# A change to a kernel

A Trainium2 kernel in raw Bass. Each change is traced through the code before it is run; then its result is given, and at the end why.

## The inputs

From the reference program:

~~~python
kernel_name = 'mk_flamingo_gated_d1_seqx_r8_c1d5ba'
~~~

The reference program's inputs, by name, type and shape:

~~~text
x: float32 [16, 128, 128]
ctx_768: float32 [16, 77, 96]
g_xattn: float32 [1]
g_ffn: float32 [1]
L0_xattn_Wq: float32 [128, 128]
L0_xattn_bq: float32 [128]
L0_xattn_Wkv: float32 [256, 96]
L0_xattn_bkv: float32 [256]
L0_xattn_Wo: float32 [128, 128]
L0_xattn_bo: float32 [128]
L0_ffn_Wg: float32 [4, 128, 4]
L0_ffn_bg: float32 [4, 4]
L0_ffn_W1: float32 [4, 128, 512]
L0_ffn_b1: float32 [4, 512]
L0_ffn_W2: float32 [4, 512, 128]
L0_ffn_b2: float32 [4, 128]
~~~

## The kernel

This version passes the check below. Parts that the changes do not touch are left out, as marked.

~~~python
from contextlib import ExitStack
import concourse.bass as bass
from concourse import mybir
P = 128
F32 = mybir.dt.float32
F32R = mybir.dt.float32r
ALU = mybir.AluOpType
ACT = mybir.ActivationFunctionType
AX = mybir.AxisListType
EPS = 1e-5
def flamingo_gated_block(
    nc: bass.Bass,
    x: bass.AP,
    ctx_in: bass.AP,
    g_xattn: bass.AP,
    g_ffn: bass.AP,
    Wq: bass.AP,
    bq: bass.AP,
    Wkv: bass.AP,
    bkv: bass.AP,
    Wo: bass.AP,
    bo: bass.AP,
# ... lines 23 to 29 left out
):
    B, L, D = x.shape
    M, C = ctx_in.shape[1:]
    ROUNDS, _, E = Wg.shape
    F = W1.shape[2]
    H = 16
    DH = D // H
    SCALE = float(DH) ** -0.5
    HQ = 32 // DH
    NQ = P // 32
    VW = DH + 2
    HS = 3
    PT = -(-H * M // P)
    N = B * L
    CH = 512
    NC = N // CH
    TC = CH // P
    NF = F // P
    BG = B // TC
    STEPS = ROUNDS * NC
    HM = HQ * M
    GATE_OPS = 11
    assert L == P and D == P and H == HQ * NQ and N % CH == 0 and F == NF * P and B % TC == 0
    tiles = [min(P, H * M - P * c) for c in range(PT)]
    head0 = [min(P * c // M, H - HS) for c in range(PT)]
    assert all((P * c + n - 1) // M < h + HS for c, (n, h) in enumerate(zip(tiles, head0)))
    TG = [(0, 4), (4, 8), (8, PT)]
    assert M <= P and C <= P and TC * M <= CH and F == CH and NF == 4 and STEPS == B
    with ExitStack() as stack:
        def sb(name, shape, dt=F32):
            return stack.enter_context(nc.sbuf_tensor(name, shape, dt))
        def sem(name):
            return stack.enter_context(nc.semaphore(name))
        ps = stack.enter_context(nc.psum_tensor("ps", [P, 8, CH], F32))
# ... lines 64 to 66 left out
        before = sb("before", [P, E, E])
        after = sb("after", [P, E, E])
# ... lines 69 to 71 left out
        NCOL = E * NF + E + 2
        rows_in = sb("rows_in", [NCOL, P])
        cols = sb("cols", [P, NCOL])
# ... lines 75 to 101 left out
        xn = sb("xn", [P, B, D])
        qT = sb("qT", [P, N])
        kT = sb("kT", [P, B * M])
        q_hi = sb("q_hi", [P, L], F32R)
        q_lo = sb("q_lo", [P, L], F32R)
        k_f = sb("k_f", [P, HQ, M])
        k_hi = sb("k_hi", [P, HQ * M], F32R)
        k_lo = sb("k_lo", [P, HQ * M], F32R)
        row_head = sb("row_head", [P, PT, H])
        v_st = sb("v_st", [P, PT, HS * VW])
        shifted = sb("shifted", [P, NQ, HM])
        prob = sb("prob", [P, H * M])
        probT = sb("probT", [P, PT, L])
# ... lines 115 to 117 left out
        oT_sb = sb("oT_sb", [P, L])
        cur = sb("cur", [P, N])
        xnT = cur
        x_hi = sb("x_hi", [P, CH], F32R)
        x_lo = sb("x_lo", [P, CH], F32R)
        cwb_sb = sb("cwb_sb", [P, 2, CH])
        contrib = sb("contrib", [P, 2, CH])
        lga = sb("lga", [P, TC, E])
        lg = sb("lg", [P, TC, E])
        beat_ge = sb("beat_ge", [P, TC, E, E])
# ... lines 128 to 137 left out
        def early(name, shape, dt=F32):
            return attention.enter_context(nc.sbuf_tensor(name, shape, dt))
# ... lines 140 to 144 left out
        v_blk = early("v_blk", [P, PT, B, HS * VW])
        ctx_sb = early("ctx_sb", [M, B, C])
        ctxT = early("ctxT", [C, B * M])
        attention.close()
        g_sb = sb("g_sb", [P, NF, CH])
        h_hi = sb("h_hi", [P, 2, NF, CH], F32R)
        h_lo = sb("h_lo", [P, 2, NF, CH], F32R)
        x_in = [sem(f"x_in{c}") for c in range(BG)]
# ... lines 153 to 172 left out
        pre_mm = sem("pre_mm")
        pre_act = sem("pre_act")
        pre_dve = sem("pre_dve")
        k_stage = sem("k_stage")
        v_stage = sem("v_stage")
        v_split = sem("v_split")
        pick_ready = sem("pick_ready")
        w_hi = sem("w_hi")
        q_stage = sem("q_stage")
        w_split = sem("w_split")
        scores_done = sem("scores_done")
        mx_done = sem("mx_done")
        sub_done = sem("sub_done")
        exp_done = sem("exp_done")
        pt_done = sem("pt_done")
        pt_moved = sem("pt_moved")
        pv_done = sem("pv_done")
# ... lines 190 to 194 left out
        x1_done = sem("x1_done")
# ... lines 196 to 217 left out
        SC = 0
        TB = 4
        OB = ps[:, 6, 0:H * VW]
        OT = ps[:, 7, 0:L]
        AO = ps[:, 7, L:L + D]
        YB = 4
        CWB = ps[:, 6, :]
        LG = ps[:, 7, 0:TC * ROUNDS * 2 * E]
        LG_N = ROUNDS * 2 * E
        WS = E * F // B
        J_W, J_CTX, J_K, J_V = 0, 1, 1 + BG, 1 + 2 * BG
        J_XN, J_Q = 1 + 3 * BG, 1 + 4 * BG
        J_VF = 1 + 5 * BG
        JOBS = J_VF + PT
        on_dve = [J_V <= j < J_XN or J_VF <= j for j in range(JOBS)]
        NG = len(TG)
        def moved(eng, j):
            n = sum(d == on_dve[j] for d in on_dve[:j + 1])
            eng.wait_ge(pre_dve if on_dve[j] else pre_act, n)
        def bank(j):
            return ps[:, j % 8, :]
        COLS = bank(J_CTX)[:, TC * M:TC * M + NCOL]
# ... lines 240 to 264 left out
        def _(pool):
            nc.gpsimd.memset(ident[:, :], 0.0).then_inc(c_zero, 1)
            nc.gpsimd.memset(head_at[:, :, :], 1.0).then_inc(c_zero, 1)
            nc.gpsimd.memset(before[:, :, :], 1.0).then_inc(c_zero, 1)
            nc.gpsimd.memset(after[:, :, :], 1.0).then_inc(c_zero, 1)
            nc.gpsimd.memset(minus_half[:, :], -0.5).then_inc(c_zero, 1)
            nc.gpsimd.memset(pick_f[:, :, :], 0.0).then_inc(c_zero, 1)
            nc.gpsimd.memset(row_head[:, :, :], 1.0).then_inc(c_zero, 1)
            pool.wait_ge(c_zero, 7)
            nc.gpsimd.affine_select(out=ident[:, :], in_=ident[:, :], compare_op=ALU.not_equal, fill=1.0,
                                    base=0, pattern=[[-1, P]], channel_multiplier=1).then_inc(c_ready, 1)
            nc.gpsimd.affine_select(out=head_at[:, :, :], in_=head_at[:, :, :], compare_op=ALU.is_ge, fill=0.0,
                                    base=0, pattern=[[-32, NQ], [-DH, HQ]],
                                    channel_multiplier=1).then_inc(c_mask, 1)
            pool.wait_ge(c_mask, 1)
            nc.gpsimd.affine_select(out=head_at[:, :, :], in_=head_at[:, :, :], compare_op=ALU.is_ge, fill=0.0,
                                    base=DH - 1, pattern=[[32, NQ], [DH, HQ]],
# ... lines 282 to 288 left out
            nc.gpsimd.affine_select(out=row_head[:, :, :], in_=row_head[:, :, :], compare_op=ALU.is_ge, fill=0.0,
                                    base=0, pattern=[[P, PT], [-M, H]], channel_multiplier=1).then_inc(c_mask, 1)
            pool.wait_ge(c_mask, 2)
            nc.gpsimd.affine_select(out=row_head[:, :, :], in_=row_head[:, :, :], compare_op=ALU.is_ge, fill=0.0,
                                    base=M - 1, pattern=[[-P, PT], [M, H]], channel_multiplier=-1).then_inc(c_ready, 1)
            def rstd_of(n):
                pool.wait_ge(mv_ready, B * n)
                nc.gpsimd.tensor_scalar(veps[:, :], mv[:, :, 1], EPS, None, ALU.add).then_inc(veps_ready, 1)
                pool.wait_ge(veps_ready, n)
                nc.gpsimd.tensor_tensor(rstd[:, :], veps[:, :], minus_half[:, :], ALU.pow).then_inc(rstd_ready, 1)
            rstd_of(1)
            headm = head_mask[:, :].unsqueeze(2).to_broadcast([P, HQ, M])
            def stage_k(b):
                pool.wait_ge(scores_done, b)
                pool.wait_ge(k_stage, 3 * b)
                kb = kT[:, bass.ds(b * M, M)].unsqueeze(1).to_broadcast([P, HQ, M])
                nc.gpsimd.tensor_tensor(k_f[:, :, :], kb, headm, ALU.mult).then_inc(k_stage, 1)
                nc.gpsimd.tensor_tensor(k_hi[:, :].rearrange("p (h m) -> p h m", m=M), kb, headm,
                                        ALU.mult).then_inc(k_stage, 1)
                pool.wait_ge(k_stage, 3 * b + 2)
                nc.gpsimd.tensor_tensor(k_lo[:, :], k_f[:, :, :].rearrange("p h m -> p (h m)"), k_hi[:, :].bitcast(F32),
                                        ALU.subtract).then_inc(k_stage, 1)
            def stage_v(b):
                pool.wait_ge(pv_done, NG * b + NG)
                nc.gpsimd.tensor_copy(v_st[:, :, :], v_blk[:, :, bass.ds(b, 1), :]
                                      .rearrange("p c b v -> p c (b v)")).then_inc(v_stage, 1)
            def split_w(b):
                s = bass.ds(b * WS, WS)
                pool.wait_ge(w_hi, 2 * b + 2)
                nc.gpsimd.tensor_tensor(w1_lo[:, s], w1_in[:, s], w1_hi[:, s].bitcast(F32),
                                        ALU.subtract).then_inc(w_split, 1)
                nc.gpsimd.tensor_tensor(w2_lo[:, s], w2_in[:, s], w2_hi[:, s].bitcast(F32),
                                        ALU.subtract).then_inc(w_split, 1)
            pool.wait_ge(headmask_ready, 1)
            moved(pool, J_K + BG - 1)
            stage_k(0)
            pool.wait_ge(tg_ready, 1)
            pool.wait_ge(small_ld, 16 * 3)
            nc.gpsimd.tensor_scalar(bo_row[:, :], bo_row[:, :], tgates[:, 0:1], None,
                                    ALU.mult).then_inc(xres_step, 1)
            pool.wait_ge(xres_step, 1)
            for c in range(BG):
                pool.wait_ge(x_in[c], 16)
            nc.gpsimd.tensor_tensor(xres[:, :, :], x_sb[:, :, :],
                                    bo_row[:, :].unsqueeze(1).to_broadcast([P, B, D]),
                                    ALU.add).then_inc(xres_step, 1)
            pool.wait_ge(moe_ld, 16 * 3)
            moved(pool, JOBS - 1)
            stage_k(1)
            with pool.Fori(0, B - 2) as b:
                stage_v(b)
                split_w(b)
                stage_k(b + 2)
            for b in (B - 2, B - 1):
                stage_v(b)
                split_w(b)
            rstd_of(2)
            UNITS = STEPS * E
            share_v = contrib[:, :, :].rearrange("p s n -> p (s n)")
            with pool.Fori(0, UNITS) as u:
                pool.wait_ge(y_read, u + 3)
                pool.wait_ge(cur_ready, u + B)
                cc = cur[:, bass.ds(((u // E) % NC) * CH, CH)]
                nc.gpsimd.tensor_tensor(cc, cc, share_v[:, bass.ds((u % 2) * CH, CH)],
                                        ALU.add).then_inc(cur_ready, 1)
        @block.scalar
        def _(act):
            act.dma_start(ctx_sb[:, :, :], ctx_in.rearrange("b m c -> m b c")).then_inc(ctx_ld, 16)
            act.dma_start(gates[:, 0:1], g_xattn.rearrange("(o a) -> o a", o=1).to_broadcast([P, 1])).then_inc(gates_ld, 16)
            act.dma_start(gates[:, 1:2], g_ffn.rearrange("(o a) -> o a", o=1).to_broadcast([P, 1])).then_inc(gates_ld, 16)
            act.dma_start(rows_in[0:E * NF, :], b1.rearrange("e (k p) -> (e k) p", p=P)).then_inc(rows_ld, 16)
            act.dma_start(rows_in[E * NF:E * NF + E, :], b2).then_inc(rows_ld, 16)
            act.dma_start(rows_in[NCOL - 2:NCOL - 1, :], bq.unsqueeze(0)).then_inc(rows_ld, 16)
            act.dma_start(rows_in[NCOL - 1:NCOL, :].rearrange("o (h d) -> o h d", h=H),
                          bkv_v[0].unsqueeze(0)).then_inc(rows_ld, 16)
            act.dma_start(bv_row[:, :].rearrange("p (h d) -> p h d", h=H),
                          bkv_v[1].unsqueeze(0).to_broadcast([P, H, DH])).then_inc(small_ld, 16)
            act.dma_start(bo_row[:, :], bo.unsqueeze(0).to_broadcast([P, D])).then_inc(small_ld, 16)
            act.dma_start(bg_row[:, :], bg.rearrange("r e -> (r e)").unsqueeze(0)
                          .to_broadcast([P, ROUNDS * E])).then_inc(small_ld, 16)
            act.sem_inc(gelu_done, NF)
            act.sem_inc(pt_moved, NG)
# ... lines 371 to 376 left out
            nc.scalar.activation(wT[0:C, 1:3, :], bank(J_W)[0:C, P:3 * P].rearrange("p (a b) -> p a b", a=2), ACT.Copy)
            nc.scalar.activation(wT[:, 3, :], bank(J_W)[:, 3 * P:4 * P], ACT.Copy).then_inc(pre_act, 1)
            act.wait_ge(pre_mm, J_CTX + 1)
            nc.scalar.activation(cols[:, :], COLS, ACT.Copy).then_inc(cols_ready, 1)
            act.wait_ge(cols_ready, 1)
            for c in range(BG):
                act.wait_ge(pre_mm, J_CTX + c + 1)
                nc.scalar.activation(ctxT[:, TC * M * c:TC * M * (c + 1)], bank(J_CTX + c)[0:C, 0:TC * M],
                                     ACT.Copy).then_inc(pre_act, 1)
            for c in range(BG):
                act.wait_ge(pre_mm, J_K + c + 1)
# ... lines 388 to 390 left out
            nc.scalar.activation(pick[:, :], pick_f[:, :, :].rearrange("m h n -> m (h n)"),
                                 ACT.Copy).then_inc(pick_ready, 1)
            for c in range(BG):
                act.wait_ge(pre_mm, J_XN + c + 1)
                nc.scalar.activation(xnT[:, CH * c:CH * (c + 1)], bank(J_XN + c), ACT.Copy).then_inc(pre_act, 1)
            for c in range(BG):
                act.wait_ge(pre_mm, J_Q + c + 1)
                nc.scalar.activation(qT[:, CH * c:CH * (c + 1)], bank(J_Q + c),
                                     ACT.Identity, bias=bq_c[:, 0:1]).then_inc(pre_act, 1)
            def move_pt(b, g):
                first, end = TG[g]
                act.wait_ge(pt_done, NG * b + g + 1)
                act.wait_ge(pv_done, NG * b + g + 1)
                nc.scalar.activation(probT[:, first:end, :], ps[:, TB + g % 2, 0:(end - first) * L]
                                     .rearrange("p (c l) -> p c l", l=L), ACT.Copy).then_inc(pt_moved, 1)
            def move_oT(b):
                act.wait_ge(oT_done, b + 1)
                nc.scalar.activation(oT_sb[:, :], OT, ACT.Copy).then_inc(oT_moved, 1)
            def split_w(b):
                w = bass.ds(b * WS, WS)
                nc.scalar.activation(w1_hi[:, w], w1_in[:, w], ACT.Copy).then_inc(w_hi, 1)
                nc.scalar.activation(w2_hi[:, w], w2_in[:, w], ACT.Copy).then_inc(w_hi, 1)
            def attend(b, first=False):
                act.wait_ge(sub_done, b + 1)
                if not first:
                    act.wait_ge(pt_done, NG * b)
                nc.scalar.activation(prob[:, :], shifted[:, :, :].rearrange("p q n -> p (q n)"), ACT.Exp,
                                     scale=SCALE).then_inc(exp_done, 1)
                if not first:
                    move_oT(b - 1)
                split_w(b)
                for g in range(NG):
                    move_pt(b, g)
            act.wait_ge(moe_ld, 16 * 3)
            attend(0, first=True)
            with act.Fori(1, B) as b:
                attend(b)
            move_oT(B - 1)
            for c in range(NC):
                act.wait_ge(curT_done, c + 1)
                nc.scalar.activation(cur[:, CH * c:CH * (c + 1)], ps[:, 4 + c, :], ACT.Copy).then_inc(cur_ready, TC)
            def gelu(n, e, k):
                act.wait_ge(w1_done, n + 1)
                act.wait_ge(lo_done, n + 1)
                nc.scalar.activation(g_sb[:, k, :], ps[:, k, :], ACT.Gelu_apprx_tanh,
                                     bias=b1_c[:, e * NF + k:e * NF + k + 1]).then_inc(gelu_done, 1)
            def high(n, u, e, k):
                act.wait_ge(gelu_done, n + NF + 1)
                act.wait_ge(y_done, u + 1)
                nc.scalar.activation(h_hi[:, e % 2, k, :], g_sb[:, k, :], ACT.Copy).then_inc(hi_act, 1)
            def hidden(u, e, gate=None):
                n = u * NF
                gelu(n, e, 0)
                gelu(n + 1, e, 1)
                high(n + 1, u, e, 1)
                if gate is not None:
                    act.wait_ge(gate_step, GATE_OPS * (gate + 1))
                    nc.scalar.activation(th[:, :, :], half_d[:, :, :], ACT.Tanh).then_inc(th_done, 1)
                gelu(n + 2, e, 2)
                gelu(n + 3, e, 3)
                high(n + 3, u, e, 3)
            def move_cwb(u, e):
                act.wait_ge(cwb_done, u + 1)
                act.wait_ge(y_read, u + 1)
                nc.scalar.activation(cwb_sb[:, e % 2, :], CWB, ACT.Copy).then_inc(cwb_moved, 1)
            hidden(0, 0, gate=0)
            with act.Fori(0, STEPS - 1) as i:
# ... lines 458 to 467 left out
        def _(dve):
            dve.sem_inc(lo_done, NF)
            dve.sem_inc(y_read, 2)
            nc.vector.memset(vaug[:, :, :, DH:VW], 1.0).then_inc(ones_ready, 1)
            nc.vector.memset(v_blk[:, PT - 1, :, :], 0.0).then_inc(ones_ready, 1)
            def aggregate():
                for b in range(B):
                    last = nc.vector.bn_aggr(mv[:, b, :], stats[:, b, :])
                    last.then_inc(mv_ready, 1)
            def normalise(src, n):
                dve.wait_ge(rstd_ready, n)
                for b in range(B):
                    nc.vector.tensor_scalar(xn[:, b, :], src[:, b, :], mv[:, b, 0:1], rstd[:, b:b + 1],
                                            ALU.subtract, ALU.mult).then_inc(xn_ready, 1)
            def stage_q(b):
                dve.wait_ge(scores_done, b)
                qb = qT[:, bass.ds(b * L, L)]
                nc.vector.tensor_copy(q_hi[:, :], qb).then_inc(q_stage, 1)
                dve.wait_ge(q_stage, 2 * b + 1)
                nc.vector.tensor_tensor(q_lo[:, :], qb, q_hi[:, :].bitcast(F32), ALU.subtract).then_inc(q_stage, 1)
            for b in range(B):
                if b % TC == 0:
                    dve.wait_ge(x_in[b // TC], 16)
# ... lines 491 to 505 left out
            dve.wait_ge(ones_ready, 2)
            dve.wait_ge(pre_dve, BG)
            nc.vector.tensor_copy(v_hi[:, :, :, :], vaug[:, :, :, :]).then_inc(v_split, 1)
            dve.wait_ge(v_split, 1)
            nc.vector.tensor_tensor(v_lo[:, :, :, :], vaug[:, :, :, :], v_hi[:, :, :, :].bitcast(F32),
                                    ALU.subtract).then_inc(v_split, 1)
            for c in range(PT):
                n, h = tiles[c], head0[c]
# ... lines 514 to 516 left out
                    bank(J_VF + c)[0:n, 0:B * HS * VW].rearrange("p (b h v) -> p b h v", b=B, v=VW),
                    row_head[0:n, c, h:h + HS].unsqueeze(1).unsqueeze(3).to_broadcast([n, B, HS, VW]),
                    ALU.mult).then_inc(pre_dve, 1)
            moved(dve, J_Q)
            stage_q(0)
            dve.wait_ge(moe_ld, 16 * 3)
            nc.vector.tensor_copy(wg_s[:, :, 0, :], wg_in[:, :, :]).then_inc(wg_split, 1)
            dve.wait_ge(wg_split, 1)
            nc.vector.tensor_tensor(wg_s[:, :, 1, :], wg_in[:, :, :], wg_s[:, :, 0, :].bitcast(F32),
                                    ALU.subtract).then_inc(wg_split, 1)
            s_all = ps[:, SC:SC + NQ, 0:HM].rearrange("p q (h m) -> p q h m", m=M)
            mx_v = mx[:, :].rearrange("p (q h) -> p q h", q=NQ)
            o_v = OB.rearrange("p (h v) -> p h v", v=VW)
            def find_max(b):
                dve.wait_ge(scores_done, b + 1)
                nc.vector.tensor_reduce(mx_v, s_all, AX.X, ALU.max).then_inc(mx_done, 1)
            def subtract_max(b):
                dve.wait_ge(mx_done, b + 1)
                dve.wait_ge(exp_done, b)
                nc.vector.tensor_tensor(shifted[:, :, :].rearrange("p q (h m) -> p q h m", m=M), s_all,
                                        mx_v.unsqueeze(3).to_broadcast([P, NQ, HQ, M]),
                                        ALU.subtract).then_inc(sub_done, 1)
            def normalise_o(b):
                dve.wait_ge(pv_done, NG * b + 2 * NG)
                nc.vector.reciprocal(rden[:, :], o_v[:, :, DH]).then_inc(rden_done, 1)
                dve.wait_ge(rden_done, b + 1)
                nc.vector.tensor_tensor(o_n[:, :].rearrange("p (h d) -> p h d", h=H), o_v[:, :, 0:DH],
                                        rden[:, :].unsqueeze(2).to_broadcast([P, H, DH]),
                                        ALU.mult).then_inc(on_done, 1)
            def add_residual(b):
                row = bass.ds(b * D, D)
                dve.wait_ge(wo_done, b + 1)
                nc.vector.scalar_tensor_tensor(out=x1_sb[:, :, :].rearrange("p b d -> p (b d)")[:, row], in0=AO,
                                               scalar=tgates[:, 0:1],
                                               in1=xres[:, :, :].rearrange("p b d -> p (b d)")[:, row],
                                               op0=ALU.mult, op1=ALU.add).then_inc(x1_done, 1)
            def attend(b, stage=True):
                normalise_o(b - 1)
                if stage:
                    stage_q(b + 2)
                find_max(b + 1)
                add_residual(b - 1)
                subtract_max(b + 1)
            moved(dve, JOBS - 1)
            dve.wait_ge(xres_step, 2)
            find_max(0)
            stage_q(1)
            subtract_max(0)
            stage_q(2)
            find_max(1)
            subtract_max(1)
            with dve.Fori(1, B - 2) as b:
                attend(b)
            attend(B - 2, stage=False)
            for b in (B - 2, B - 1):
                normalise_o(b)
                add_residual(b)
            dve.wait_ge(x1_done, B)
            for b in range(B):
                nc.vector.bn_stats(stats[:, b, :], x1_sb[:, b, :]).then_inc(bn_step, 1)
# ... lines 577 to 580 left out
            def split_x(i):
                cc = cur[:, bass.ds((i % NC) * CH, CH)]
                dve.wait_ge(cur_ready, TC * i + TC)
                dve.wait_ge(w1_done, E * NF * i)
                nc.vector.tensor_copy(x_hi[:, :], cc).then_inc(x_hi_done, 1)
                dve.wait_ge(x_hi_done, i + 1)
                nc.vector.tensor_tensor(x_lo[:, :], cc, x_hi[:, :].bitcast(F32), ALU.subtract).then_inc(x_split, 1)
            def lo(n, e, k):
                nc.vector.tensor_tensor(h_lo[:, e % 2, k, :], g_sb[:, k, :],
                                        h_hi[:, e % 2, k, :].bitcast(F32), ALU.subtract).then_inc(lo_done, 1)
            def split_hidden(u, e, pair):
                k = 2 * pair
                n = u * NF + k
                dve.wait_ge(gelu_done, n + NF + 1)
                dve.wait_ge(y_done, u + 1)
                nc.vector.tensor_copy(h_hi[:, e % 2, k, :], g_sb[:, k, :]).then_inc(hi_dve, 1)
                dve.wait_ge(hi_dve, 2 * u + pair + 1)
                lo(n, e, k)
                dve.wait_ge(hi_act, 2 * u + pair + 1)
                lo(n + 1, e, k + 1)
            def share(u, e):
                dve.wait_ge(y_done, u + 3)
                dve.wait_ge(cwb_moved, u + 2)
                dve.wait_ge(cur_ready, B + u - 1)
                nc.vector.scalar_tensor_tensor(out=contrib[:, e % 2, :], in0=ps[:, YB + e % 2, :],
                                               scalar=b2_c[:, e:e + 1], in1=cwb_sb[:, e % 2, :],
                                               op0=ALU.add, op1=ALU.mult).then_inc(y_read, 1)
            def router(i):
                t = [GATE_OPS * i]
                def step(ins):
                    t[0] = t[0] + 1
                    ins.then_inc(gate_step, 1)
                def settle():
                    dve.wait_ge(gate_step, t[0])
# ... lines 615 to 645 left out
            def weights(i):
                dve.wait_ge(th_done, i + 1)
                nc.vector.tensor_scalar(wgt[:, :, :], th[:, :, :], 0.5, 0.5, ALU.mult,
                                        ALU.add).then_inc(wgt_done, 1)
                dve.wait_ge(wgt_done, i + 1)
                dve.wait_ge(cwb_moved, E * i + 1)
                nc.vector.scalar_tensor_tensor(out=cw[:, :, :], in0=rank[:, :, :], scalar=2.0,
                                               in1=wgt[:, :, :], op0=ALU.is_lt, op1=ALU.mult).then_inc(cw_ready, 1)
            def unit(i, e, last=False):
                u = i * E + e
                if e == E - 1 and not last:
                    router(i + 1)
                if not (last and e == E - 1):
                    split_hidden(u + 1, (e + 1) % E, 0)
                    if e == E - 2 and not last:
                        split_x(i + 1)
                    split_hidden(u + 1, (e + 1) % E, 1)
                if e == E - 1 and not last:
                    weights(i + 1)
                share(u, e)
# ... lines 666 to 682 left out
        def _(pe):
# ... lines 684 to 702 left out
            for c in range(BG):
# ... lines 704 to 706 left out
                mm(bank(J_K + c)[:, 0:TC * M], wT[0:C, 1, :], ctxT[:, TC * M * c:TC * M * (c + 1)],
                   start=True, stop=True).then_inc(pre_mm, 1)
            for b in range(B):
                j = J_V + b // TC
# ... lines 711 to 724 left out
            for c in range(BG):
                j = J_Q + c
                moved(pe, j - 8)
                moved(pe, J_XN + c)
                mm(bank(j), wT[:, 0, :], xnT[:, CH * c:CH * (c + 1)], start=True, stop=True).then_inc(pre_mm, 1)
            pe.wait_ge(v_split, 2)
            pe.wait_ge(pick_ready, 1)
# ... lines 732 to 736 left out
                    t = mm(bank(j)[0:n, 0:B * HS * VW].rearrange("p (b x) -> p b x", b=B), pick[:, P * c:P * c + n],
                           v[:, :, h, :].rearrange("m b h v -> m b (h v)"), start=m == 0, stop=m == 1)
                t.then_inc(pre_mm, 1)
            def scores(b):
                pe.wait_ge(q_stage, 2 * b + 2)
                pe.wait_ge(k_stage, 3 * b + 3)
                pe.wait_ge(sub_done, b)
                passes = ((q_hi, k_hi), (q_hi, k_lo), (q_lo, k_hi))
                for n, (qs, ks) in enumerate(passes):
                    for q in range(NQ):
                        rows = slice(32 * q, 32 * q + 32)
                        t = mm(ps[:, SC + q, 0:HM], qs[rows, :], ks[rows, :],
                               start=n == 0, stop=n == len(passes) - 1)
                t.then_inc(scores_done, 1)
            def transpose_probs(b, g):
                pe.wait_ge(exp_done, b + 1)
                pe.wait_ge(pt_moved, NG * b + NG + (1 if g == 2 else 0))
                for k, c in enumerate(range(*TG[g])):
                    t = tr(ps[0:tiles[c], TB + g % 2, k * L:(k + 1) * L], prob[:, P * c:P * c + tiles[c]], ident[:, :])
                t.then_inc(pt_done, 1)
            def weigh_values(b, g):
                pe.wait_ge(pt_moved, NG * b + g + NG + 1)
                if g == 0:
                    pe.wait_ge(v_stage, b + 1)
                    pe.wait_ge(on_done, b)
                for c in range(*TG[g]):
                    n, h = tiles[c], head0[c]
                    t = mm(OB[:, h * VW:(h + HS) * VW], probT[0:n, c, :], v_st[0:n, c, :],
                           start=c == 0, stop=c == PT - 1, skip_group_check=True)
                t.then_inc(pv_done, 1)
            def transpose_o(b):
                pe.wait_ge(on_done, b + 1)
                tr(OT, o_n[:, :], ident[:, :]).then_inc(oT_done, 1)
            def project_o(b):
                pe.wait_ge(oT_moved, b + 1)
                mm(AO, oT_sb[:, :], wT[:, 3, :], start=True, stop=True).then_inc(wo_done, 1)
            def attend(b, first=False, last=False):
                if not last:
                    scores(b + 1)
                if not first:
                    transpose_o(b - 1)
                for g in range(NG):
                    transpose_probs(b, g)
                if not first:
                    project_o(b - 1)
                for g in range(NG):
                    weigh_values(b, g)
            moved(pe, JOBS - 1)
            scores(0)
            attend(0, first=True)
            with pe.Fori(1, B - 1) as b:
                attend(b)
            attend(B - 1, last=True)
            transpose_o(B - 1)
            project_o(B - 1)
            pe.wait_ge(x1_done, B)
            for b in range(B):
                pe.wait_ge(xn_ready, B + b + 1)
                t = tr(ps[:, 4 + b // TC, (b % TC) * L:(b % TC + 1) * L], xn[:, b, :], ident[:, :])
                if b % TC == TC - 1:
                    t.then_inc(curT_done, 1)
            def logits(i):
                pe.wait_ge(x_split, i + 1)
                pe.wait_ge(gate_step, GATE_OPS * i)
                for t in range(TC):
                    o = LG[:, t * LG_N:(t + 1) * LG_N]
                    wg = wg_s[:, :, :, :].rearrange("p r s e -> p (r s e)")
                    mm(o, x_hi[:, t * P:(t + 1) * P], wg, start=True, stop=False)
                    m = mm(o, x_lo[:, t * P:(t + 1) * P], wg, start=False, stop=True)
                m.then_inc(logits_done, 1)
            def up(u, e):
                for k in range(NF):
                    n = u * NF + k
                    w = slice(e * F + k * P, e * F + (k + 1) * P)
                    pe.wait_ge(gelu_done, n + 1)
                    mm(ps[:, k, :], w1_hi[:, w], x_hi[:, :], start=True, stop=False)
                    mm(ps[:, k, :], w1_hi[:, w], x_lo[:, :], start=False, stop=False)
                    mm(ps[:, k, :], w1_lo[:, w], x_hi[:, :], start=False, stop=True).then_inc(w1_done, 1)
            def spread(u, i, e):
                if e == 0:
                    pe.wait_ge(cw_ready, i + 1)
                pe.wait_ge(cwb_moved, u + 1)
                for t in range(TC):
                    m = tr(CWB[:, t * P:(t + 1) * P], cw[:, t, e:e + 1].to_broadcast([P, P]), ident[:, :])
                m.then_inc(cwb_done, 1)
            def down(u, e):
                pe.wait_ge(y_read, u + 1)
                yb = ps[:, YB + e % 2, :]
                for k in range(NF):
                    w = slice((e * NF + k) * D, (e * NF + k + 1) * D)
                    pe.wait_ge(lo_done, u * NF + k + NF + 1)
                    hh, hl = h_hi[:, e % 2, k, :], h_lo[:, e % 2, k, :]
                    mm(yb, w2_hi[:, w], hh, start=k == 0, stop=False)
                    mm(yb, w2_hi[:, w], hl, start=False, stop=False)
                    m = mm(yb, w2_lo[:, w], hh, start=False, stop=k == NF - 1)
                m.then_inc(y_done, 1)
# ... lines 833 to 857 left out
_INS = ["x", "ctx_768", "g_xattn", "g_ffn", "L0_xattn_Wq", "L0_xattn_bq", "L0_xattn_Wkv", "L0_xattn_bkv",
        "L0_xattn_Wo", "L0_xattn_bo", "L0_ffn_Wg", "L0_ffn_bg", "L0_ffn_W1", "L0_ffn_b1", "L0_ffn_W2", "L0_ffn_b2"]
def kernel(**inputs):
# ... lines 861 to 866 left out
    for name in _INS:
        a = _np.ascontiguousarray(inputs[name])
        arrays[f"in_{name}_dram"] = a
        args.append(nc.dram_tensor(f"in_{name}_dram", a.shape, _mybir.dt.from_np(a.dtype), kind="ExternalInput").ap())
    x = inputs["x"]
    args.append(nc.dram_tensor("out_0_dram", x.shape, _mybir.dt.float32, kind="ExternalOutput").ap())
# ... lines 873 to 876 left out
~~~

## The check

Each version is built for the chip and then run in the instruction-level simulator with its race detector on. The run must end, and the outputs must be finite and agree with the reference within bounds. A version can fail by a data race, a semaphore race, a deadlock, NaN or inf, wrong values, a read of memory that it has not written, or a refusal by the build. The simulator fills memory that was never written with NaN and refuses most reads of bytes that still belong to an earlier tile. The race detector takes semaphore waits and drains, with what follows from them, as order. Queue order serves between TensorE's matmuls and transposes, except in the row-tile case below; on another engine it does not order a compute instruction's write after an earlier compute instruction's read, whatever the distance. It also counts as data races, when nothing orders them, two engines on one PSUM bank and 32-partition quadrant, reads included; two matmuls from different row tiles of one tiling mode into one bank and quadrant; and two Pool instructions in which different Q7 cores both read or both write the same 16 partitions, the cores being counted from each operand's start partition. A wait on an engine's compute instruction covers its earlier compute instructions. Most reads of SBUF or PSUM bytes last written under another tensor's name are refused, padding included.

## Change 1, to the kernel above

~~~diff
--- before.py
+++ after.py
@@ -54,6 +54,7 @@
     head0 = [min(P * c // M, H - HS) for c in range(PT)]
     assert all((P * c + n - 1) // M < h + HS for c, (n, h) in enumerate(zip(tiles, head0)))
     TG = [(0, 4), (4, 8), (8, PT)]
+    PVS = [(0, 3), (3, 6), (6, 8), (8, PT)]
     assert M <= P and C <= P and TC * M <= CH and F == CH and NF == 4 and STEPS == B
     with ExitStack() as stack:
         def sb(name, shape, dt=F32):
@@ -102,13 +103,13 @@
         xn = sb("xn", [P, B, D])
         qT = sb("qT", [P, N])
         kT = sb("kT", [P, B * M])
-        q_hi = sb("q_hi", [P, L], F32R)
-        q_lo = sb("q_lo", [P, L], F32R)
+        q_hi = sb("q_hi", [P, 2, NQ, L], F32R)
+        q_lo = sb("q_lo", [P, 2, NQ, L], F32R)
         k_f = sb("k_f", [P, HQ, M])
-        k_hi = sb("k_hi", [P, HQ * M], F32R)
-        k_lo = sb("k_lo", [P, HQ * M], F32R)
+        k_hi = sb("k_hi", [P, 2, HQ * M], F32R)
+        k_lo = sb("k_lo", [P, 2, HQ * M], F32R)
         row_head = sb("row_head", [P, PT, H])
-        v_st = sb("v_st", [P, PT, HS * VW])
+        v_st = sb("v_st", [P, 2, PT, HS * VW])
         shifted = sb("shifted", [P, NQ, HM])
         prob = sb("prob", [P, H * M])
         probT = sb("probT", [P, PT, L])
@@ -118,10 +119,6 @@
         oT_sb = sb("oT_sb", [P, L])
         cur = sb("cur", [P, N])
         xnT = cur
-        x_hi = sb("x_hi", [P, CH], F32R)
-        x_lo = sb("x_lo", [P, CH], F32R)
-        cwb_sb = sb("cwb_sb", [P, 2, CH])
-        contrib = sb("contrib", [P, 2, CH])
         lga = sb("lga", [P, TC, E])
         lg = sb("lg", [P, TC, E])
         beat_ge = sb("beat_ge", [P, TC, E, E])
@@ -146,6 +143,10 @@
         ctx_sb = early("ctx_sb", [M, B, C])
         ctxT = early("ctxT", [C, B * M])
         attention.close()
+        contrib = sb("contrib", [P, 2, CH])
+        cwb_sb = sb("cwb_sb", [P, 2, CH])
+        x_lo = sb("x_lo", [P, CH], F32R)
+        x_hi = sb("x_hi", [P, CH], F32R)
         g_sb = sb("g_sb", [P, NF, CH])
         h_hi = sb("h_hi", [P, 2, NF, CH], F32R)
         h_lo = sb("h_lo", [P, 2, NF, CH], F32R)
@@ -178,7 +179,9 @@
         v_split = sem("v_split")
         pick_ready = sem("pick_ready")
         w_hi = sem("w_hi")
-        q_stage = sem("q_stage")
+        q_zero = sem("q_zero")
+        q_hi_done = sem("q_hi_done")
+        q_lo_done = sem("q_lo_done")
         w_split = sem("w_split")
         scores_done = sem("scores_done")
         mx_done = sem("mx_done")
@@ -298,19 +301,20 @@
                 nc.gpsimd.tensor_tensor(rstd[:, :], veps[:, :], minus_half[:, :], ALU.pow).then_inc(rstd_ready, 1)
             rstd_of(1)
             headm = head_mask[:, :].unsqueeze(2).to_broadcast([P, HQ, M])
-            def stage_k(b):
-                pool.wait_ge(scores_done, b)
+            def stage_k(b, s, first=False):
+                if not first:
+                    pool.wait_ge(scores_done, 2 * b - 2)
                 pool.wait_ge(k_stage, 3 * b)
                 kb = kT[:, bass.ds(b * M, M)].unsqueeze(1).to_broadcast([P, HQ, M])
                 nc.gpsimd.tensor_tensor(k_f[:, :, :], kb, headm, ALU.mult).then_inc(k_stage, 1)
-                nc.gpsimd.tensor_tensor(k_hi[:, :].rearrange("p (h m) -> p h m", m=M), kb, headm,
+                nc.gpsimd.tensor_tensor(k_hi[:, s, :].rearrange("p (h m) -> p h m", m=M), kb, headm,
                                         ALU.mult).then_inc(k_stage, 1)
                 pool.wait_ge(k_stage, 3 * b + 2)
-                nc.gpsimd.tensor_tensor(k_lo[:, :], k_f[:, :, :].rearrange("p h m -> p (h m)"), k_hi[:, :].bitcast(F32),
+                nc.gpsimd.tensor_tensor(k_lo[:, s, :], k_f[:, :, :].rearrange("p h m -> p (h m)"), k_hi[:, s, :].bitcast(F32),
                                         ALU.subtract).then_inc(k_stage, 1)
-            def stage_v(b):
-                pool.wait_ge(pv_done, NG * b + NG)
-                nc.gpsimd.tensor_copy(v_st[:, :, :], v_blk[:, :, bass.ds(b, 1), :]
+            def stage_v(b, s):
+                pool.wait_ge(pv_done, NG * b)
+                nc.gpsimd.tensor_copy(v_st[:, s, :, :], v_blk[:, :, bass.ds(b, 1), :]
                                       .rearrange("p c b v -> p c (b v)")).then_inc(v_stage, 1)
             def split_w(b):
                 s = bass.ds(b * WS, WS)
@@ -321,7 +325,8 @@
                                         ALU.subtract).then_inc(w_split, 1)
             pool.wait_ge(headmask_ready, 1)
             moved(pool, J_K + BG - 1)
-            stage_k(0)
+            stage_k(0, 0, first=True)
+            stage_k(1, 1, first=True)
             pool.wait_ge(tg_ready, 1)
             pool.wait_ge(small_ld, 16 * 3)
             nc.gpsimd.tensor_scalar(bo_row[:, :], bo_row[:, :], tgates[:, 0:1], None,
@@ -334,14 +339,18 @@
                                     ALU.add).then_inc(xres_step, 1)
             pool.wait_ge(moe_ld, 16 * 3)
             moved(pool, JOBS - 1)
-            stage_k(1)
-            with pool.Fori(0, B - 2) as b:
-                stage_v(b)
+            def stage(b, s, last=False):
+                stage_v(b, s)
                 split_w(b)
-                stage_k(b + 2)
-            for b in (B - 2, B - 1):
-                stage_v(b)
-                split_w(b)
+                if not last:
+                    stage_k(b + 2, s)
+            stage(0, 0)
+            stage(1, 1)
+            with pool.Fori(1, B // 2 - 1) as j:
+                stage(2 * j, 0)
+                stage(2 * j + 1, 1)
+            stage(B - 2, 0, last=True)
+            stage(B - 1, 1, last=True)
             rstd_of(2)
             UNITS = STEPS * E
             share_v = contrib[:, :, :].rearrange("p s n -> p (s n)")
@@ -410,21 +419,45 @@
                 w = bass.ds(b * WS, WS)
                 nc.scalar.activation(w1_hi[:, w], w1_in[:, w], ACT.Copy).then_inc(w_hi, 1)
                 nc.scalar.activation(w2_hi[:, w], w2_in[:, w], ACT.Copy).then_inc(w_hi, 1)
-            def attend(b, first=False):
-                act.wait_ge(sub_done, b + 1)
+            def exponentials(b, half, first=False):
+                cols = slice(half * 2 * HM, (half + 1) * 2 * HM)
+                act.wait_ge(sub_done, 2 * b + half + 1)
                 if not first:
                     act.wait_ge(pt_done, NG * b)
-                nc.scalar.activation(prob[:, :], shifted[:, :, :].rearrange("p q n -> p (q n)"), ACT.Exp,
-                                     scale=SCALE).then_inc(exp_done, 1)
+                nc.scalar.activation(prob[:, cols], shifted[:, :, :].rearrange("p q n -> p (q n)")[:, cols],
+                                     ACT.Exp, scale=SCALE).then_inc(exp_done, 1)
+            def stage_q(b, s, first=False):
                 if not first:
-                    move_oT(b - 1)
+                    act.wait_ge(scores_done, 2 * b - 2)
+                for q in range(NQ):
+                    rows = slice(32 * q, 32 * q + 32)
+                    t = nc.scalar.activation(q_hi[rows, s, q, :], qT[rows, bass.ds(b * L, L)], ACT.Copy)
+                t.then_inc(q_hi_done, 1)
+            def attend(b, s, first=False, scores=True, queries=True):
+                if queries:
+                    stage_q(b + 2, s)
                 split_w(b)
                 for g in range(NG):
                     move_pt(b, g)
+                if not first:
+                    move_oT(b - 1)
+                if scores:
+                    exponentials(b + 1, 0)
+                    exponentials(b + 1, 1)
+            moved(act, J_Q + BG - 1)
+            act.wait_ge(q_zero, 2)
+            stage_q(0, 0, first=True)
+            stage_q(1, 1, first=True)
             act.wait_ge(moe_ld, 16 * 3)
-            attend(0, first=True)
-            with act.Fori(1, B) as b:
-                attend(b)
+            exponentials(0, 0, first=True)
+            exponentials(0, 1, first=True)
+            attend(0, 0, first=True)
+            attend(1, 1)
+            with act.Fori(1, B // 2 - 1) as j:
+                attend(2 * j, 0)
+                attend(2 * j + 1, 1)
+            attend(B - 2, 0, queries=False)
+            attend(B - 1, 1, scores=False, queries=False)
             move_oT(B - 1)
             for c in range(NC):
                 act.wait_ge(curT_done, c + 1)
@@ -479,12 +512,15 @@
                 for b in range(B):
                     nc.vector.tensor_scalar(xn[:, b, :], src[:, b, :], mv[:, b, 0:1], rstd[:, b:b + 1],
                                             ALU.subtract, ALU.mult).then_inc(xn_ready, 1)
-            def stage_q(b):
-                dve.wait_ge(scores_done, b)
-                qb = qT[:, bass.ds(b * L, L)]
-                nc.vector.tensor_copy(q_hi[:, :], qb).then_inc(q_stage, 1)
-                dve.wait_ge(q_stage, 2 * b + 1)
-                nc.vector.tensor_tensor(q_lo[:, :], qb, q_hi[:, :].bitcast(F32), ALU.subtract).then_inc(q_stage, 1)
+            nc.vector.memset(q_hi[:, :, :, :].bitcast(F32), 0.0).then_inc(q_zero, 1)
+            nc.vector.memset(q_lo[:, :, :, :].bitcast(F32), 0.0).then_inc(q_zero, 1)
+            def stage_q(b, s):
+                dve.wait_ge(q_hi_done, b + 1)
+                for q in range(NQ):
+                    rows = slice(32 * q, 32 * q + 32)
+                    t = nc.vector.tensor_tensor(q_lo[rows, s, q, :], qT[rows, bass.ds(b * L, L)],
+                                                q_hi[rows, s, q, :].bitcast(F32), ALU.subtract)
+                t.then_inc(q_lo_done, 1)
             for b in range(B):
                 if b % TC == 0:
                     dve.wait_ge(x_in[b // TC], 16)
@@ -517,24 +553,27 @@
                     bank(J_VF + c)[0:n, 0:B * HS * VW].rearrange("p (b h v) -> p b h v", b=B, v=VW),
                     row_head[0:n, c, h:h + HS].unsqueeze(1).unsqueeze(3).to_broadcast([n, B, HS, VW]),
                     ALU.mult).then_inc(pre_dve, 1)
-            moved(dve, J_Q)
-            stage_q(0)
+            moved(dve, J_Q + BG - 1)
+            dve.wait_ge(q_zero, 2)
+            stage_q(0, 0)
+            stage_q(1, 1)
             dve.wait_ge(moe_ld, 16 * 3)
             nc.vector.tensor_copy(wg_s[:, :, 0, :], wg_in[:, :, :]).then_inc(wg_split, 1)
             dve.wait_ge(wg_split, 1)
             nc.vector.tensor_tensor(wg_s[:, :, 1, :], wg_in[:, :, :], wg_s[:, :, 0, :].bitcast(F32),
                                     ALU.subtract).then_inc(wg_split, 1)
-            s_all = ps[:, SC:SC + NQ, 0:HM].rearrange("p q (h m) -> p q h m", m=M)
             mx_v = mx[:, :].rearrange("p (q h) -> p q h", q=NQ)
             o_v = OB.rearrange("p (h v) -> p h v", v=VW)
-            def find_max(b):
-                dve.wait_ge(scores_done, b + 1)
-                nc.vector.tensor_reduce(mx_v, s_all, AX.X, ALU.max).then_inc(mx_done, 1)
-            def subtract_max(b):
-                dve.wait_ge(mx_done, b + 1)
-                dve.wait_ge(exp_done, b)
-                nc.vector.tensor_tensor(shifted[:, :, :].rearrange("p q (h m) -> p q h m", m=M), s_all,
-                                        mx_v.unsqueeze(3).to_broadcast([P, NQ, HQ, M]),
+            def shift(b, half, first=False):
+                two = slice(2 * half, 2 * half + 2)
+                scores = ps[:, SC + 2 * half:SC + 2 * half + 2, 0:HM].rearrange("p q (h m) -> p q h m", m=M)
+                dve.wait_ge(scores_done, 2 * b + half + 1)
+                nc.vector.tensor_reduce(mx_v[:, two, :], scores, AX.X, ALU.max).then_inc(mx_done, 1)
+                dve.wait_ge(mx_done, 2 * b + half + 1)
+                if not first:
+                    dve.wait_ge(exp_done, 2 * b + half - 1)
+                nc.vector.tensor_tensor(shifted[:, two, :].rearrange("p q (h m) -> p q h m", m=M), scores,
+                                        mx_v[:, two, :].unsqueeze(3).to_broadcast([P, 2, HQ, M]),
                                         ALU.subtract).then_inc(sub_done, 1)
             def normalise_o(b):
                 dve.wait_ge(pv_done, NG * b + 2 * NG)
@@ -550,27 +589,30 @@
                                                scalar=tgates[:, 0:1],
                                                in1=xres[:, :, :].rearrange("p b d -> p (b d)")[:, row],
                                                op0=ALU.mult, op1=ALU.add).then_inc(x1_done, 1)
-            def attend(b, stage=True):
-                normalise_o(b - 1)
-                if stage:
-                    stage_q(b + 2)
-                find_max(b + 1)
-                add_residual(b - 1)
-                subtract_max(b + 1)
+            def attend(b, s, scores=True, queries=True, values=True, residual=True):
+                if scores:
+                    shift(b + 1, 0)
+                if values:
+                    normalise_o(b - 1)
+                if scores:
+                    shift(b + 1, 1)
+                if queries:
+                    stage_q(b + 2, s)
+                if residual:
+                    add_residual(b - 2)
             moved(dve, JOBS - 1)
             dve.wait_ge(xres_step, 2)
-            find_max(0)
-            stage_q(1)
-            subtract_max(0)
-            stage_q(2)
-            find_max(1)
-            subtract_max(1)
-            with dve.Fori(1, B - 2) as b:
-                attend(b)
-            attend(B - 2, stage=False)
-            for b in (B - 2, B - 1):
-                normalise_o(b)
-                add_residual(b)
+            shift(0, 0, first=True)
+            shift(0, 1, first=True)
+            attend(0, 0, values=False, residual=False)
+            attend(1, 1, residual=False)
+            with dve.Fori(1, B // 2 - 1) as j:
+                attend(2 * j, 0)
+                attend(2 * j + 1, 1)
+            attend(B - 2, 0, queries=False)
+            attend(B - 1, 1, scores=False, queries=False)
+            attend(B, 0, scores=False, queries=False)
+            add_residual(B - 1)
             dve.wait_ge(x1_done, B)
             for b in range(B):
                 nc.vector.bn_stats(stats[:, b, :], x1_sb[:, b, :]).then_inc(bn_step, 1)
@@ -737,57 +779,68 @@
                     t = mm(bank(j)[0:n, 0:B * HS * VW].rearrange("p (b x) -> p b x", b=B), pick[:, P * c:P * c + n],
                            v[:, :, h, :].rearrange("m b h v -> m b (h v)"), start=m == 0, stop=m == 1)
                 t.then_inc(pre_mm, 1)
-            def scores(b):
-                pe.wait_ge(q_stage, 2 * b + 2)
-                pe.wait_ge(k_stage, 3 * b + 3)
-                pe.wait_ge(sub_done, b)
+            def scores(b, s, q, first=False):
+                if q == 0:
+                    pe.wait_ge(q_lo_done, b + 1)
+                    pe.wait_ge(k_stage, 3 * b + 3)
+                if q % 2 == 0 and not first:
+                    pe.wait_ge(sub_done, 2 * b - 1 + q // 2)
                 passes = ((q_hi, k_hi), (q_hi, k_lo), (q_lo, k_hi))
                 for n, (qs, ks) in enumerate(passes):
-                    for q in range(NQ):
-                        rows = slice(32 * q, 32 * q + 32)
-                        t = mm(ps[:, SC + q, 0:HM], qs[rows, :], ks[rows, :],
-                               start=n == 0, stop=n == len(passes) - 1)
-                t.then_inc(scores_done, 1)
+                    t = mm(ps[:, SC + q, 0:HM], qs[:, s, q, :], ks[:, s, :], start=n == 0, stop=n == len(passes) - 1)
+                if q % 2 == 1:
+                    t.then_inc(scores_done, 1)
             def transpose_probs(b, g):
-                pe.wait_ge(exp_done, b + 1)
+                pe.wait_ge(exp_done, 2 * b + (1 if TG[g][1] * P <= 2 * HM else 2))
                 pe.wait_ge(pt_moved, NG * b + NG + (1 if g == 2 else 0))
                 for k, c in enumerate(range(*TG[g])):
                     t = tr(ps[0:tiles[c], TB + g % 2, k * L:(k + 1) * L], prob[:, P * c:P * c + tiles[c]], ident[:, :])
                 t.then_inc(pt_done, 1)
-            def weigh_values(b, g):
-                pe.wait_ge(pt_moved, NG * b + g + NG + 1)
-                if g == 0:
+            def weigh_values(b, s, first, end):
+                if first == 0:
                     pe.wait_ge(v_stage, b + 1)
                     pe.wait_ge(on_done, b)
-                for c in range(*TG[g]):
+                for c in range(first, end):
+                    for g, tg in enumerate(TG):
+                        if c == tg[0]:
+                            pe.wait_ge(pt_moved, NG * b + g + NG + 1)
                     n, h = tiles[c], head0[c]
-                    t = mm(OB[:, h * VW:(h + HS) * VW], probT[0:n, c, :], v_st[0:n, c, :],
+                    t = mm(OB[:, h * VW:(h + HS) * VW], probT[0:n, c, :], v_st[0:n, s, c, :],
                            start=c == 0, stop=c == PT - 1, skip_group_check=True)
-                t.then_inc(pv_done, 1)
-            def transpose_o(b):
+                    if any(c == tg[1] - 1 for tg in TG):
+                        t.then_inc(pv_done, 1)
+            def transpose_o(b, first=False):
                 pe.wait_ge(on_done, b + 1)
+                if not first:
+                    pe.wait_ge(x1_done, b)
                 tr(OT, o_n[:, :], ident[:, :]).then_inc(oT_done, 1)
             def project_o(b):
                 pe.wait_ge(oT_moved, b + 1)
                 mm(AO, oT_sb[:, :], wT[:, 3, :], start=True, stop=True).then_inc(wo_done, 1)
-            def attend(b, first=False, last=False):
-                if not last:
-                    scores(b + 1)
-                if not first:
-                    transpose_o(b - 1)
-                for g in range(NG):
-                    transpose_probs(b, g)
-                if not first:
-                    project_o(b - 1)
-                for g in range(NG):
-                    weigh_values(b, g)
+            def attend(b, s, logits=True, values=True, project=True, probs=True):
+                for q in range(NQ):
+                    if logits:
+                        scores(b + 1, 1 - s, q)
+                    if q == 1 and project:
+                        project_o(b - 2)
+                    if values:
+                        weigh_values(b - 1, 1 - s, *PVS[q])
+                if probs:
+                    for g in range(NG):
+                        transpose_probs(b, g)
+                if values:
+                    transpose_o(b - 1, first=not project)
             moved(pe, JOBS - 1)
-            scores(0)
-            attend(0, first=True)
-            with pe.Fori(1, B - 1) as b:
-                attend(b)
-            attend(B - 1, last=True)
-            transpose_o(B - 1)
+            for q in range(NQ):
+                scores(0, 0, q, first=True)
+            attend(0, 0, values=False, project=False)
+            attend(1, 1, project=False)
+            with pe.Fori(1, B // 2 - 1) as j:
+                attend(2 * j, 0)
+                attend(2 * j + 1, 1)
+            attend(B - 2, 0)
+            attend(B - 1, 1, logits=False)
+            attend(B, 0, logits=False, probs=False)
             project_o(B - 1)
             pe.wait_ge(x1_done, B)
             for b in range(B):
~~~

### Trace

1. The diff, in order.
 - `PVS` is new.
 - `q_hi`/`q_lo` become `[P, 2, NQ, L]`; `k_hi`/`k_lo` and `v_st` get two slots.
 - `x_hi`, `x_lo`, `cwb_sb`, `contrib` move after `attention.close()`.
 - `q_stage` becomes `q_zero`, `q_hi_done`, `q_lo_done`.
 - Pool: `stage_k`, `stage_v` take slots, and the loop runs over pairs.
 - ACT: exp in halves, `stage_q` writes `q_hi`, `move_oT` comes later.
 - DVE: two memsets, `q_lo` only, `shift` per half, residual one trip later.
 - PE: scores per `q` with K=128 interleaved with the previous `weigh_values`; `transpose_o` last, `project_o` one trip later.

2. Shapes. D=P=128, H=16, so DH=8, HQ=4, NQ=4, VW=10. The third TG group is nonempty only when H*M > 1024, so M > 64 and 2*HM = 8M is at least 520. Group 0 reads 512 columns of `prob`, so its wait of `2 * b + 1` suffices; group 1 reads up to column 1024 and takes `2 * b + 2` unless 2*HM reaches 1024. Since TC*M <= 512 holds M to 128, the condition stays right. PVS covers 0..PT-1 once and in order.

3. Does K=128 change the scores? `q_hi[rows, s, q, :]` fills only quadrant q of block q; the rest is zero from the memsets. `k_hi` has masked kT in all partitions, finite. The product is therefore the old 32-row sum. All score matmuls now use the whole array, so no two row tiles meet in a bank. The zeros are written before any data: ACT and DVE both wait `q_zero` 2. The memsets write through `bitcast(F32)`; whether the builder wants an F32R producer there is not settled by the printed lines, but zero is exact in either format.

4. Operand legality: the ACT copies and DVE subtracts start at partitions 0, 32, 64, 96 with 32 rows, all in SBUF, and both DVE inputs share a quadrant. The Trainium skill's page on VectorE warns of two SBUF inputs in different quadrants; that does not arise.

5. Can `q_hi` slot s be overwritten early? In `attend(b, s)` ACT stages b+2 and waits `scores_done` >= 2(b+2)-2 = 2b+2. Scores 0..b give two increments each, 2b+2, so `scores(b)` is complete. The DVE read of `q_hi` for b came before `q_lo_done` b+1, for which PE waited. DVE rewrites `q_lo` only after `q_hi_done` b+3, which follows that ACT wait. Slots: scores(b+1) uses 1-s, the parity of b+1. qT is finished: `moved(act, J_Q + BG - 1)`, and DVE waits likewise.

6. `k` slots: Pool waits 2b'-2, with b'=2 needing 2, which is scores(0). Single `k_f` is rewritten after `k_stage` 3b', i.e. after the previous `k_lo`. PE waits 3b+3. kT is complete before both early stagings through `moved(pool, J_K + BG - 1)`.

7. `v_st`: the old wait NG*b+NG for the previous reader means `pv_done` starts at 3 (its preset is in unseen lines, but `move_pt(0,0)` also needs 1 before any weighing). weigh(b-2) complete gives 3+3(b-1)=3b, exactly the new wait. Increments fire at c=3, 7, PT-1, so `move_pt` still finds `probT` group g of b-1 read at 3b+g+1.

8. Banks 0-3. scores(b, q=0) waits `sub_done` 2b-1, half 0 of b-1; q=2 waits 2b, half 1. `shift(b, 0)` waits `scores_done` 2b+1 and reads banks 0,1 while PE may write 2,3: different banks. `mx` rewrite: `scores_done` 2b+half+1 follows PE's wait for that half's previous subtract. `shifted` rewrite: `exp_done` 2b+half-1 is exp(b-1, half). `prob` rewrite: `pt_done` NG*b.
 For scores(0), prologue readers of banks are covered by `moved(pe, JOBS - 1)` for DVE and by `q_lo_done` 1, behind ACT's own `moved`.

9. Banks 4, 5: waits unchanged. Bank 6: `on_done` b precedes c=0 of weigh(b); `rden` and `o_n` rewrites sit behind `pv_done`, and transpose_o(b-1) precedes weigh(b) in PE order. Bank 7: could transpose_o(b-1) meet the DVE read of AO(b-2)? It waits `x1_done` >= b-1, so residuals 0..b-2 are done. project_o(b-2) waits `oT_moved` b-1. ACT rewrites `oT_sb` for b-1 after `oT_done` b, issued after project_o(b-2). The interleaved matmul groups lie in different banks, so no start flag clears another's bits.

10. Deadlock, first trips. PE scores(0); DVE shift(0,0), shift(0,1); ACT exp(0). PE attend(0): scores(1) needs `sub_done` 1 then 2, transposes need exp 1, 2 and `pt_moved` 3, then 4 from ACT move_pt(0,0). ACT first does stage_q(2), needing `scores_done` 2: met. DVE shift(1,0) needs `exp_done` 1: met; stage_q(2) needs `q_hi_done` 3: met. PE attend(1): weigh(0), transposes(1), transpose_o(0), which needs DVE normalise_o(0), placed after shift(2,0), whose scores precede weigh(0).

11. Middle trip b. PE transpose_o(b-1) needs residual(b-2); DVE reaches it after stage_q(b+2), which needs ACT's first act in attend(b). That needs ACT attend(b-1) finished: exp(b), from DVE attend(b-1). PE project_o(b-2) needs move_oT(b-2), ACT attend(b-1), from PE's attend(b-1) end. ACT move_oT(b-1) precedes exp(b+1), but PE reaches transpose_o(b-1) without exp(b+1), and DVE shift(b+1) needs only exp(b). Pool stage(b-1) needs `w_hi` 2b, early in ACT attend(b-1). No cycle.

12. Last trips: pairs cover 2..B-3. PE attend(B): project_o(B-2), weigh(B-1) from slot 1, transpose_o(B-1) on residual(B-2), then project_o(B-1). DVE attend(B) does normalise_o(B-1), residual(B-2), then residual(B-1). `x1_done` ends at B, q/k stagings end at B-1, v at B-1.

13. Moved buffers overlay early tensors. First writer is DVE `split_x(0)`, behind `cur_ready`, `curT_done`, `xn_ready`, `rstd_ready` 2, and Pool issues `rstd_of(2)` after its last `stage_v`. `cwb_sb` and `contrib` come later still and are written before reading. Space: 12 KiB leaves the permanent part, growth is 7168 for q, 32M for k and 120*PT for v, with M=77 about 10.8 KB. The late overlay is 40+12 KiB against an early set partly unseen; the total cannot be formed.

14. Weighing: every slot and bank closes by count. The riskiest new access is transpose_o(b-1) into bank 7 against the delayed residual read, closed by `pe.wait_ge(x1_done, b)`. Residual doubt is the build: the F32 memset over an F32R tensor, and space. Forecast: it passes.

Verdict before the run: it passes the check (chance of passing: 86 in 100).

### Result

The version passed the check.

## Why change 1 passed

A near version failed with a data race:

~~~text
RaceCondition: Single-core race (core 0)
READ(qT) without proper synchronization with prior op WRITE(qT) which is Activation instruction #29, but this READ is only synchronized with Activation instructions through #28.
Prior Instruction I-364 : ACT Activation wait:S[pre_mm]>=18 out=[dt.float32@qT_set:[[2048, 128], [1, 512]]] in=[dt.float32@ps_set+512:[[4096, 128], [1, 512]], dt.float32@cols_set+20:[[22, 128], [1, 1]], 1, 0] func=ActivationFunctionType.Identity  update:S[pre_act]++1
Current Instruction I-372 : ACT Activation wait:S[q_zero]>=2 out=[dt.float32r@q_hi_set:[[1024, 32], [1, 128]]] in=[dt.float32@qT_set:[[2048, 32], [1, 128]], 0, 1, 0] func=ActivationFunctionType.Copy 
~~~

From that version to this one (the hunks that bear on the fault; 6 others are left out):

~~~diff
--- before.py
+++ after.py
@@ -445,4 +445,5 @@
                     exponentials(b + 1, 0)
                     exponentials(b + 1, 1)
+            moved(act, J_Q + BG - 1)
             act.wait_ge(q_zero, 2)
             stage_q(0, 0, first=True)
~~~

The easiest place to break was `qT`. Before the change, VectorE staged the queries and read `qT` behind `moved(dve, J_Q)`. Now ScalarE's `stage_q` copies `qT` into `q_hi`, and ScalarE itself wrote `qT` in the `J_Q` moves. Queue order alone does not order that read after that write. The line `moved(act, J_Q + BG - 1)` does. The message's `S[pre_mm]>=18` gives `J_Q` = 17 and so `BG` = 4. Of jobs 0 to 20, four are on VectorE, so the line waits for `pre_act` 17, all four `qT` chunks.

The near version lacked it. Its message pairs I-364, the `ACT.Identity` write of the first 512 columns of `qT`, with I-372, the first `ACT.Copy` into `q_hi`. I-372 carries only `S[q_zero]>=2`, which counts VectorE's memsets, and is "only synchronized with Activation instructions through #28", one short of the writer, #29.

The deciding rule, that off TensorE a same-engine read after write needs a wait or an explicit drain, comes from the check's terms, and the message shows it for this pair. The Trainium skill's VectorE page agrees: it reports stale reads between adjacent instructions, a ScalarE case included. Whether this pair, further apart in the queue, would go stale on a chip is not run.

The trace in hindsight. Step 5 decided it: "qT is finished: `moved(act, J_Q + BG - 1)`". Step 14 instead ranked `transpose_o` on bank 7 as riskiest.

Step 10, "whose scores precede weigh(0)": half 0 of scores(2) ends at `q == 1`, after `PVS[0]`, chunks 0 to 2, of weigh(0).

Step 11, "needs only exp(b)": `shift(b + 1, half)` also waits for `scores_done` 2b+half+3.

Step 12, "project_o(B-2), weigh(B-1)": chunks 0 to 2 of weigh(B-1) come first.

None of these makes a cycle. The `pv_done` preset in step 7 and the first writer in step 13 rested on left-out lines. The pass settles both build doubts, the F32 memset over F32R and the space.

To carry over. When staging moves to the engine that produced its source, check for a semaphore wait covering that engine's own earlier writes; the cross-engine wait used before does not move with it.
